# A change to a kernel

A Trainium2 kernel in raw Bass. Each change is traced through the code before it is run; then its result is given, and at the end why.

## The inputs

From the reference program:

~~~python
kernel_name = 'mk_early_fusion_d4_tok_img256_r4_555438'
~~~

The reference program's inputs, by name, type and shape:

~~~text
x: float32 [4, 1, 128, 512]
txt: float32 [4, 512, 64]
L0_tok_W: float32 [64, 64]
L0_tok_b: float32 [64]
L0_tok_pos_embed: float32 [1, 1024, 64]
L0_attn_Wq: float32 [64, 64]
L0_attn_bq: float32 [64]
L0_attn_Wk: float32 [64, 64]
L0_attn_bk: float32 [64]
L0_attn_Wv: float32 [64, 64]
L0_attn_bv: float32 [64]
L0_ffn_Wr: float32 [64, 8]
L0_ffn_br: float32 [8]
L0_ffn_W1: float32 [8, 64, 128]
L0_ffn_b1: float32 [8, 128]
L0_ffn_W2: float32 [8, 128, 64]
L0_ffn_b2: float32 [8, 64]
L0_ffn_gamma: float32 [64]
L0_ffn_beta: float32 [64]
L1_attn_w_qkv: float32 [192, 64]
L1_attn_b_qkv: float32 [192]
L1_attn_w_proj: float32 [64, 64]
L1_attn_b_proj: float32 [64]
L1_ffn_route_id: int32 [64]
L1_ffn_Wi: float32 [128, 64]
L1_ffn_bi: float32 [128]
L1_ffn_Wr: float32 [2, 16, 128, 128]
L1_ffn_br: float32 [2, 16, 128]
L1_ffn_Ws: float32 [2, 1, 128, 128]
L1_ffn_bs: float32 [2, 1, 128]
L1_ffn_Wo: float32 [64, 128]
L1_ffn_bo: float32 [64]
L2_attn_W: float32 [64, 64]
L2_attn_b: float32 [64]
L2_ffn_router_w: float32 [32, 64]
L2_ffn_router_b: float32 [32]
L2_ffn_W1: float32 [32, 64, 16]
L2_ffn_b1: float32 [32, 16]
L2_ffn_W2: float32 [32, 16, 64]
L2_ffn_b2: float32 [32, 64]
L3_attn_ln_gamma: float32 [64]
L3_attn_ln_beta: float32 [64]
L3_attn_Wq: float32 [64, 64]
L3_attn_bq: float32 [64]
L3_attn_Wk: float32 [64, 64]
L3_attn_bk: float32 [64]
L3_attn_Wv: float32 [64, 64]
L3_attn_bv: float32 [64]
L3_attn_Wpos: float32 [64, 64]
L3_attn_u_bias: float32 [4, 16]
L3_attn_v_bias: float32 [4, 16]
L3_attn_Wout: float32 [64, 64]
L3_attn_bout: float32 [64]
L3_ffn_ln1_w: float32 [64]
L3_ffn_ln2_w: float32 [64]
L3_ffn_wq: float32 [64, 64]
L3_ffn_wk: float32 [32, 64]
L3_ffn_wv: float32 [32, 64]
L3_ffn_wo: float32 [64, 64]
L3_ffn_router_w: float32 [8, 64]
L3_ffn_w1: float32 [8, 170, 64]
L3_ffn_w2: float32 [8, 64, 170]
L3_ffn_w3: float32 [8, 170, 64]
~~~

## The kernel

This version passes the check below. Parts that the changes do not touch are left out, as marked.

~~~python
import concourse.bass as bass
from concourse import mybir
from contextlib import ExitStack
import numpy as np
F32 = mybir.dt.float32
I32 = mybir.dt.int32
F32R = mybir.dt.float32r
BF16 = mybir.dt.bfloat16
ALU = mybir.AluOpType
ACT = mybir.ActivationFunctionType
AX = mybir.AxisListType
B, D, P = 4, 64, 128
NP_, NT = 1024, 512
S = NP_ + NT
T = S // P
TP = NP_ // P
NB = S // 512
# ... lines 18 to 23 left out
HEADS, DH = 4, 16
# ... lines 25 to 36 left out
SIGNALS = {
    "embed": {"weights_spread": 2, "rstd_ready": 2, "xt_copied": 3, "emb_psum": 1, "xt_psum": 3, "stack_psum": 6, "high_ready": 6, "low_ready": 6,
        "v_psum": 2, "vec_step": 13, "var_ready": 2, "normed": 1},
    "attn0": {"strips_ready": 12, "strips_copied": 12, "probs_ready": 24, "rows_summed": 12, "pt_by_act": 24, "scores_ready": 12, "pt_psum": 36, "ctx_ready": 12,
        "max_ready": 12, "pt_by_vec": 12, "vec_step": 12, "ctx_copied": 12},
    "mean0": {"rstd_ready": 2, "mean_psum": 1, "logit_psum": 1, "vec_step": 12, "var_ready": 2, "normed": 1,
        "mean_ready": 1},
    "route0": {"exp_out": 3, "vec_step": 33, "exp_in": 3},
    "moe0": {"rstd_ready": 4, "xt_copied": 3, "hid_ready": 6, "xt_psum": 3, "hid_psum": 6, "out_psum": 2,
        "vec_step": 43, "var_ready": 4, "normed": 1, "weights_ready": 1},
    "qkv1": {"weights_spread": 4, "rstd_ready": 2, "xt_copied": 3, "high_ready": 12, "xt_psum": 3, "stack_psum": 12,
        "v_psum": 2, "vec_step": 12, "var_ready": 2, "normed": 1, "low_ready": 12},
    "attn1": {"strips_ready": 24, "strips_copied": 24, "probs_ready": 48, "rows_summed": 24, "pt_by_act": 48, "scores_ready": 24, "pt_psum": 72, "ctx_ready": 24,
        "max_ready": 24, "pt_by_vec": 24, "vec_step": 24, "ctx_copied": 24},
    "moe1": {"rstd_ready": 2, "xt_copied": 6, "hid_ready": 3, "expert_ready": 8, "xt_psum": 6, "proj_psum": 2,
        "hid_psum": 3, "expert_psum": 8, "out_psum": 2, "bias_ready": 1, "vec_step": 15, "var_ready": 2, "normed": 1},
    "sim2": {"pool_step": 1, "rstd_ready": 3, "xt_copied": 6, "xt_psum": 6, "v_psum": 2, "vec_step": 17,
        "var_ready": 3, "normed": 2, "square_psum": 1},
    "attn2": {"moments_psum": 2, "deviation": 1, "var_ready": 1, "row_copied": 12, "counted": 60, "thresholds_ready": 16, "probs_ready": 12,
        "scores_ready": 12, "unsure_summed": 12, "pt_psum": 12, "pt_by_act": 12, "pt_by_vec": 7, "strips_ready": 12, "strips_copied": 12,
        "ctx_ready": 12, "vec_step": 222, "unsure_ready": 12, "sparse_ready": 12, "ctx_copied": 12},
    "moe2": {"rstd_ready": 2, "xt_copied": 6, "hid_ready": 12, "xt_psum": 6, "logit_psum": 1, "hid_psum": 12,
        "out_psum": 2, "vec_step": 18, "var_ready": 2, "normed": 2},
    "rel3a": {"pool_step": 8, "upper_cleared": 1, "rstd_ready": 4, "rot_used": 6, "xt_copied": 3, "qv_ready": 6,
        "content_ready": 6, "xt_psum": 3, "v_psum": 2, "q_psum": 6, "k_psum": 6, "rot_psum": 6, "vec_step": 27,
        "bias_ready": 1, "var_ready": 4, "normed": 1, "v_copied": 1, "k_copied": 6, "rot_ready": 6},
    "attn3a": {"strips_ready": 24, "strips_copied": 24, "queries_alone": 24, "probs_ready": 48, "rows_summed": 24, "pt_by_act": 48, "scores_ready": 24, "side_ready": 24,
        "pt_psum": 72, "ctx_ready": 24, "vec_step": 48, "side_read": 24, "max_ready": 24, "pt_by_vec": 24,
        "ctx_copied": 24},
    "rel3b": {"pool_step": 6, "rot_used": 6, "qv_ready": 6, "content_ready": 6, "q_psum": 6, "k_psum": 6,
        "rot_psum": 6, "k_copied": 6, "rot_ready": 6},
    "attn3b": {"strips_ready": 24, "strips_copied": 24, "queries_alone": 24, "probs_ready": 48, "rows_summed": 24, "pt_by_act": 48, "scores_ready": 24, "side_ready": 24,
        "pt_psum": 72, "ctx_ready": 24, "vec_step": 48, "side_read": 24, "max_ready": 24, "pt_by_vec": 24,
        "ctx_copied": 24},
# ... lines 71 to 79 stand in the diff
}
def const_layout():
    return [
        ("ident", P, P), ("mask_low", P, P), ("mask_line", P, P + 1),
        ("mean", P, P), ("half", P, 2 * T), ("iota8", P, 8), ("iota32", P, 32),
        ("tok_w", 65, D), ("pos", P, TP * D),
        ("q0", 65, D), ("k0", 65, D), ("v0", 65, D),
        ("wr0", 65, E0), ("w1_0", 65, E0 * F0), ("w2_0", P, E0 * D), ("b2_0", P, E0 * D), ("gamma0", P, D), ("beta0", P, D),
        ("q1", 65, D), ("k1", 65, D), ("v1", 65, D), ("proj1", 65, D),
        ("wi1", 65, HID1), ("ws1", P, 2 * HID1), ("bs1", P, 2), ("wo1", P, D), ("bo1", P, D),
        ("w2a", 65, D), ("rw2", 65, E2), ("w1_2", P, C2 * P), ("w2_2", P, C2 * D), ("b2_2", P, D),
        ("gamma3", P, D), ("beta3", P, D), ("wq3", 64, HEADS * 80), ("bq3", 80, HEADS), ("uv3", 80, HEADS),
        ("v3", 65, D), ("wk3", 65, HEADS * DH), ("wpos3", DH, HEADS * 2 * D), ("wout3", 65, D),
        ("rot_c", 64, S), ("rot_s", 64, S),
        ("rms1", P, D), ("rms2", P, D), ("wo4", 64, D),
        ("rt4", 64, E3), ("w2_4", HC3, E3 * 2 * D), ("w1_4", P, E3 * 2 * HC3), ("w3_4", P, E3 * 2 * HC3),
# ... lines 96 to 98 left out
CONST_AT = {}
# ... lines 100 to 106 left out
class Ledger:
# ... lines 108 to 115 left out
    def before(self, phase, name):
        phases = self.phases(phase)
        return sum(SIGNALS[p].get(name, 0) for p in phases[:phases.index(phase)])
# ... lines 119 to 132 left out
class Phase:
    def __init__(self, ledger, name):
        self.led, self.name, self.mine = ledger, name, {}
    def mark(self, name):
        self.mine[name] = self.mine.get(name, 0) + 1
        seen = self.led.seen.setdefault(self.name, {})
        seen[name] = seen.get(name, 0) + 1
        return self.led.sems[name], 1
    def after(self, name, k):
        return self.led.sems[name], self.led.before(self.name, name) + k
    def own(self, name):
        return self.after(name, self.mine[name])
# ... lines 145 to 147 left out
PLAN = [
    ["embed", "attn0", "mean0"],
    ["route0"],
    ["moe0", "qkv1", "attn1", "moe1", "sim2", "attn2", "moe2", "rel3a", "attn3a", "rel3b", "attn3b",
     "rope4", "attn4", "moe4"],
# ... lines 153 to 156 left out
def build(nc, consts, patches, txt, route, w_route, pe_low, pe_up, out):
    with ExitStack() as ctx:
# ... lines 159 to 168 left out
        ctxt = sb("ctxt", [P, T, D])
# ... lines 170 to 183 left out
        big = sb("big", [P, 4 * S])
        setup_in = big
        rope_t = sb("rope_t", [P, 2, T, DH])
        w_qkv4 = sb("w_qkv4", [P, P])
        row_max = sb("row_max", [P, NB, 16])
        ident_b = sb("ident_b", [P, P], BF16)
        future_b = sb("future_b", [P, P], BF16)
# ... lines 191 to 196 left out
        rinv = sb("rinv", [P, 48])
# ... lines 198 to 211 left out
        bias3 = sb("bias3", [80, HEADS])
# ... lines 213 to 215 left out
        ps = ctx.enter_context(nc.psum_tensor("ps", [P, 8, 512], F32))
        xp = qup[0:65, 0, 0:NP_]
        txt_in = qup[:, 1, 0:(T - TP) * D].rearrange("p (t d) -> p t d", d=D)
        prob = big[:, 0:2 * S].rearrange("p (s n) -> p s n", s=2)
        pt = big[:, 2 * S:4 * S].rearrange("p (s g n) -> p s g n", s=2, g=NB)
        hid = big[:, :].rearrange("p (c n) -> p c n", c=4)
        xt2 = qup[:, 0, :]
        xa = big[:, 0:S].rearrange("p (t n) -> p t n", n=P)
        work = qup[:, 0, :]
        twice = big[:, 0:2 * P].rearrange("p (w r d) -> p w r d", w=2, r=2)
        spread = big[:, 0:4 * P].rearrange("p (w h r d) -> p w h r d", w=2, h=2, r=4)
        sparse = work
        qt = qlo[:, 0, :]
        row_copy = (held[:, 0, :], held[:, 1, :], big[:, S:2 * S], big[:, 3 * S:4 * S], qlo[:, 1, :], qup[:, 1, :])
        qv = big[:, 0:2 * 512].rearrange("p (s n) -> p s n", s=2)
        rt1 = big[0:D, 1024:2048].rearrange("p (s n) -> p s n", s=2)
        rt2 = big[0:D, 2048:3072].rearrange("p (s n) -> p s n", s=2)
# ... lines 233 to 239 stand in the diff
        hh = big[0:HC3, 1024:1024 + 2048].rearrange("p (s c n) -> p s c n", s=2, c=2)
        moe_w = big[:, 4096:4096 + 512]
        xx = big[:, 4608:4608 + T * P].rearrange("p (t r d) -> p t r d", r=2, d=D)
        def K(name):
            rows, at, cols = CONST_AT[name]
            return cst[0:rows, at:at + cols]
        def W(name):
            _, at, cols = CONST_AT[name]
            return cst[:, at:at + cols]
        STACK_BANKS = (0, 1, 2, 3, 7)
        ident = K("ident")
        v4 = v[:, :, :].rearrange("p t (g d) -> p t g d", g=2)
        wsi = K("ws1").rearrange("p (l n) -> p l n", l=2)
        spare = ctxt[:, :, :].rearrange("p t d -> p (t d)")
        moments = spare[:, 0:D + 1]
        cur = spare[:, 80:80 + 2 * T].rearrange("p (k n) -> p k n", k=2)
# ... lines 256 to 279 left out
        def chain(ph, eng):
            def link(ins):
                ins.then_inc(*ph.mark("vec_step"))
                eng.wait_ge(*ph.own("vec_step"))
            return link
        def pool_chain(ph, pool):
            def link(ins):
                ins.then_inc(*ph.mark("pool_step"))
                pool.wait_ge(*ph.own("pool_step"))
            return link
        def bc(ap, shape):
            return ap.unsqueeze(2).to_broadcast(shape)
        def per_token(ap):
            return ap.unsqueeze(1).to_broadcast([P, T, D])
        def norm_vec(ph, dve, src, dst, n, centre=True, eps=LN_EPS):
            done = [0, 0]
            tiles_of = [slice(0, T // 2), slice(T // 2, T)]
            def in_turn(step):
                for k, t in enumerate(tiles_of):
                    if done[k]:
                        dve.wait_ge(*ph.after("vec_step", done[k]))
                    step(t).then_inc(*ph.mark("vec_step"))
                    done[k] = ph.mine["vec_step"]
# ... lines 303 to 312 left out
            for k, t in enumerate(tiles_of):
                dve.wait_ge(*ph.after("vec_step", done[k]))
                nc.vector.tensor_scalar(st[:, 3, t], st[:, 2, t], 1.0 / D, eps, ALU.mult, ALU.add)\
                    .then_inc(*ph.mark("var_ready"))
            for k, t in enumerate(tiles_of):
                dve.wait_ge(*ph.after("rstd_ready", 2 * n - 1 + k))
                nc.vector.tensor_tensor(dst[:, t, :], xc[:, t, :], each(st[:, 4, :], t), ALU.mult)\
                    .then_inc(*ph.mark("vec_step"))
            dve.wait_ge(*ph.own("vec_step"))
        def norm_pool(ph, pool, n):
            for k, t in enumerate((slice(0, T // 2), slice(T // 2, T))):
                pool.wait_ge(*ph.after("var_ready", 2 * n - 1 + k))
                nc.gpsimd.tensor_tensor(st[:, 4, t], st[:, 3, t], K("half")[:, t], ALU.pow).then_inc(*ph.mark("rstd_ready"))
                pool.wait_ge(*ph.own("rstd_ready"))
        def clear_upper(ph, pool):
            nc.gpsimd.memset(qlo[D:P, :, :], 0.0).then_inc(*ph.mark("pool_step"))
            pool.wait_ge(*ph.own("pool_step"))
        def ready_vec(ph, dve, name="normed"):
            nc.vector.tensor_copy(st[:, 15, 0:1], st[:, 4, 0:1]).then_inc(*ph.mark(name))
        def keep_clock(bank, n):
            for _ in range(n):
                nc.tensor.matmul(ps[:, bank, :], ident, K("pos"), start=True, stop=True)
        def transpose_pe(ph, src, banks, width=D):
            for t in range(T):
                ins = nc.tensor.transpose(ps[0:width, banks[t // 4], (t % 4) * P:(t % 4 + 1) * P], src[:, t, :], ident)
                if t % 4 == 3:
                    ins.then_inc(*ph.mark("xt_psum"))
        def transpose_act(ph, act, dst, banks, n0=0, width=D):
            for j in range(NB):
                act.wait_ge(*ph.after("xt_psum", n0 + j + 1))
                nc.scalar.copy(dst[0:width, 512 * j:512 * (j + 1)], ps[0:width, banks[j], :]).then_inc(*ph.mark("xt_copied"))
        def rows_pe(ph, w, src, banks, name, n=D):
# ... lines 345 to 353 left out
        def qkv_pe(ph, pe):
            keep_clock(1, 9)
# ... lines 356 to 358 left out
            for i, (w, j) in enumerate(qkv_blocks()):
# ... lines 360 to 363 left out
        def qkv_act(ph, act):
            transpose_act(ph, act, xt, [0, 1, 2])
            for i, (w, j) in enumerate(qkv_blocks()):
# ... lines 367 to 369 left out
        def qkv_vec(ph, dve):
            for i, (w, j) in enumerate(qkv_blocks()):
# ... lines 372 to 385 left out
        def stack_pool(ph, pool):
            for w, name in enumerate(("q1", "k1")):
                for hd in range(2):
                    nc.gpsimd.tensor_copy(spread[:, w, hd, :, :],
                                          W(name)[:, 32 * hd:32 * hd + 32].unsqueeze(1).to_broadcast([P, 4, 32]))\
                        .then_inc(*ph.mark("weights_spread"))
                    pool.wait_ge(*ph.own("weights_spread"))
        def stack_pe(ph, pe):
# ... lines 394 to 396 left out
            for i, (hd, j, w) in enumerate(stack_blocks()):
# ... lines 398 to 405 left out
        def stack_act(ph, act):
            transpose_act(ph, act, xt, [0, 1, 2])
            for i, (hd, j, w) in enumerate(stack_blocks()):
                act.wait_ge(*ph.after("stack_psum", i + 1))
                nc.scalar.activation((q_stack, k_stack)[w][:, hd, 512 * j:512 * (j + 1)].bitcast(F32R), ps[:, 3 + i % 5, :],
                                     ACT.Identity, scale=(float(32 ** -0.5), 1.0)[w]).then_inc(*ph.mark("high_ready"))
        def stack_vec(ph, dve):
            for i, (hd, j, w) in enumerate(stack_blocks()):
                dve.wait_ge(*ph.after("high_ready", i + 1))
                for a, b in (((64, 128),), ((32, 64), (96, 128)))[w]:
                    part = (q_stack, k_stack)[w][a:b, hd, 512 * j:512 * (j + 1)]
                    ins = nc.vector.scalar_tensor_tensor(part.bitcast(F32R), ps[a:b, 3 + i % 5, :],
                                                         (float(32 ** -0.5), 1.0)[w], part, ALU.mult, ALU.subtract)
# ... lines 419 to 426 left out
        def before_groups(kind, u):
            return sum(groups(kind, q) for _, q in units_of(kind)[:u])
# ... lines 429 to 432 left out
        def copied(kind, u, g):
            name = copier(kind, g)
            last = sum(copier(kind, i) == name for i in range(g + 1))
            return name, last + sum(copier(kind, i) == name for _, q in units_of(kind)[:u] for i in range(groups(kind, q)))
        def context_of(kind, hd):
            w = {"attn0": D, "attn1": 32, "attn2": D}.get(kind, DH)
# ... lines 439 to 443 left out
        def attn_pool(ph, pool, kind):
            for u, (hd, q) in enumerate(units_of(kind)):
                if kind.startswith("attn3"):
# ... lines 447 to 450 left out
                    pool.wait_ge(*ph.own("queries_alone"))
# ... lines 452 to 454 left out
        def sum_rows(ph, pool, u):
# ... lines 456 to 458 left out
            pool.wait_ge(*ph.own("rows_summed"))
        def attn_pe(ph, pe, kind):
            units = units_of(kind)
            def scores(u, j):
# ... lines 463 to 467 left out
                bank = ps[:, 3 * (u % 2) + j, :]
                lo, hi = 4 * j, min(4 * j + 4, tiles(kind, q))
                qs = slice(q * P, (q + 1) * P)
                if kind.startswith("attn3"):
                    s = hd % 2
                    cut = min(max(q, lo), hi)
                    parts = [(lo, cut, qlo, klo), (cut, hi, qup, kup)]
                    parts = [(a, b, qq, kk) for a, b, qq, kk in parts if a < b]
                    for a, b, qq, kk in parts:
                        ins = nc.tensor.matmul(bank[:, (a - lo) * P:(b - lo) * P], qq[:, s, qs], kk[:, s, a * P:b * P],
                                               start=True, stop=True)
                elif kind == "attn1":
                    ins = nc.tensor.matmul(bank, q_stack[:, hd, qs].bitcast(F32R), k_stack[:, hd, lo * P:hi * P].bitcast(F32R),
                                           start=True, stop=True)
                else:
                    for part in range(2):
                        ins = nc.tensor.matmul(bank, q_stack[:, 0, qs].bitcast(F32R), k_stack[:, part, lo * P:hi * P].bitcast(F32R),
                                               start=(part == 0), stop=(part == 1))
                if hi == tiles(kind, q):
# ... lines 487 to 506 left out
            def context(u):
# ... lines 508 to 514 left out
                at = {"attn0": 0, "attn1": 32 * hd}.get(kind, 32 * (hd // 2))
# ... lines 516 to 533 left out
            for u in range(len(units)):
                ahead = u + 2 < len(units)
# ... lines 536 to 549 left out
        def copy_group(ph, eng, kind, u, g, copy):
# ... lines 551 to 555 left out
            copy(pt[:, slot_of(kind, u), g, 0:n], turned_bank(kind, u, g)[:, 0:n]).then_inc(*ph.mark(copier(kind, g)))
        def attn_act(ph, act, kind):
# ... lines 558 to 570 left out
            for u in range(len(units)):
                for g in range(groups(kind, units[u][1])):
                    if copier(kind, g) == "pt_by_act":
                        copy_group(ph, act, kind, u, g, nc.scalar.copy)
                if u + 1 < len(units):
                    exps(u + 1)
        def attn_vec(ph, dve, kind, dest):
            units = units_of(kind)
            link = chain(ph, dve)
            def place_side(u):
# ... lines 581 to 589 left out
                dve.wait_ge(*ph.own("side_read"))
# ... lines 591 to 606 left out
            def give(u):
                hd, q = units[u]
                dve.wait_ge(*ph.after("rows_summed", u + 1))
                link(nc.vector.reciprocal(rinv[:, u:u + 1], rowsum[:, u:u + 1]))
                dve.wait_ge(*ph.after("ctx_ready", u + 1))
                dest(u, hd, q, context_of(kind, hd), rinv[:, u:u + 1]).then_inc(*ph.mark("ctx_copied"))
            for u in range(len(units)):
                copy_group(ph, dve, kind, u, 1, nc.vector.tensor_copy)
                if u > 0:
                    take(u - 1)
                    give(u - 1)
# ... lines 618 to 622 left out
            give(len(units) - 1)
# ... lines 624 to 627 left out
        def vec_copies(u):
            return sum(by_vec(i) for i in range(u))
        def counts_in(s):
            return [(s - k + 1, k) for k in (4, 3, 2, 1, 5) if 0 <= s - k + 1 < T]
        def counted_by(s):
            return sum(len(counts_in(i)) for i in range(s + 1))
# ... lines 634 to 637 left out
        def sparse_pe(ph, pe):
# ... lines 639 to 651 left out
            def turn(u):
# ... lines 653 to 656 left out
                for i in range(T):
                    ins = nc.tensor.transpose(ps[:, 3 + i // 4, (i % 4) * P:(i % 4 + 1) * P], prob[:, 0, i * P:(i + 1) * P], ident)
                ins.then_inc(*ph.mark("pt_psum"))
            def context(u):
# ... lines 661 to 664 left out
                for i in range(T):
                    ins = nc.tensor.matmul(ps[D * (i % 2):D * (i % 2) + D, 6, 0:P], v[:, i, :],
                                           pt[:, 0, i // 4, (i % 4) * P:(i % 4 + 1) * P],
                                           start=(i < 2), stop=(i >= T - 2), skip_group_check=True)
# ... lines 669 to 686 left out
        def sparse_act(ph, act):
            def copy_row(u):
# ... lines 689 to 691 left out
                nc.scalar.copy(row_copy[u % ROWS_HELD], ps[:, 0:NB, :].rearrange("p b n -> p (b n)")).then_inc(*ph.mark("row_copied"))
            def count(s, i):
                unit, k = counts_in(s)[i]
# ... lines 695 to 700 left out
                nc.scalar.activation(counted_out[n % 3], row_copy[unit % ROWS_HELD], ACT.Sign, scale=-1.0, bias=cur[:, 0, unit:unit + 1],
                                     accum_out=signs[:, unit:unit + 1]).then_inc(*ph.mark("counted"))
            def weigh(u):
                act.wait_ge(*ph.after("sparse_ready", u + 1))
                if u >= 1:
                    act.wait_ge(*ph.after("pt_psum", u))
                nc.scalar.activation(prob[:, 0, :], sparse, ACT.Exp, accum_out=rowsum[:, u:u + 1]).then_inc(*ph.mark("probs_ready"))
            def turned(u):
# ... lines 709 to 712 left out
                nc.scalar.copy(pt[:, 0, 0:g, :].rearrange("p g n -> p (g n)"), ps[:, 3:3 + g, :].rearrange("p b n -> p (b n)"))\
                    .then_inc(*ph.mark("pt_by_act"))
            copy_row(0)
            for s in slots():
# ... lines 717 to 723 left out
                if 0 <= s - PASSES < T:
                    weigh(s - PASSES)
                if s + 1 < T:
                    copy_row(s + 1)
        def sparse_vec(ph, dve, dest):
            link = chain(ph, dve)
            def start():
# ... lines 731 to 747 left out
                dve.wait_ge(*ph.own("thresholds_ready"))
            def move(s):
                a, b = moving(s)
                n = b - a
                at = slice(a, b)
                pair = [P, 2, n]
                dve.wait_ge(*ph.after("counted", counted_by(s) - (1 if s >= PASSES - 1 else 0)))
                link(nc.vector.tensor_scalar(cur[:, 1, at], signs[:, at], -1.0, float(S - 121), ALU.mult, ALU.add))
                nc.vector.tensor_tensor(masks[:, 0, at], cur[:, 1, at], cur[:, 1, at], ALU.mult)
                nc.vector.tensor_scalar(masks[:, 1, at], cur[:, 1, at], 0.0, None, ALU.is_ge)
                nc.vector.tensor_scalar(masks[:, 2, at], cur[:, 1, at], 0.0, None, ALU.is_lt)
                link(nc.vector.tensor_scalar(ends[:, :, 1, at], ends[:, :, 1, at], KEEP, None, ALU.mult))
                for w in range(2):
                    ins = nc.vector.copy_predicated(ends[:, w, :, at], masks[:, 1 + w, at].unsqueeze(1).to_broadcast(pair).bitcast(I32),
                                                    cur[:, :, at])
                link(ins)
                nc.vector.tensor_scalar(masks[:, 0, at], masks[:, 0, at], 7.5 ** 2, None, ALU.is_gt)
                nc.vector.tensor_tensor(steps[:, 0, at], ends[:, 0, 1, at], ends[:, 1, 1, at], ALU.subtract)
                link(nc.vector.tensor_tensor(steps[:, 2, at], ends[:, 1, 0, at], ends[:, 0, 0, at], ALU.subtract))
                link(nc.vector.reciprocal(steps[:, 1, at], steps[:, 0, at]))
                link(nc.vector.tensor_tensor(steps[:, 1, at], steps[:, 1, at], ends[:, 0, 1, at], ALU.mult))
                link(nc.vector.tensor_tensor(steps[:, 1, at], steps[:, 1, at], steps[:, 2, at], ALU.mult))
                link(nc.vector.tensor_tensor(steps[:, 1, at], steps[:, 1, at], ends[:, 0, 0, at], ALU.add))
                nc.vector.copy_predicated(cur[:, 0, at], masks[:, 0, at].bitcast(I32), steps[:, 1, at]).then_inc(*ph.mark("thresholds_ready"))
                dve.wait_ge(*ph.own("thresholds_ready"))
# ... lines 773 to 777 left out
            def finish(u, step):
# ... lines 779 to 782 left out
                else:
                    give(u)
            def select(u, s):
# ... lines 786 to 817 left out
                dve.wait_ge(*ph.own("sparse_ready"))
# ... lines 819 to 821 left out
            def give(u):
                dve.wait_ge(*ph.after("probs_ready", u + 1))
                link(nc.vector.reciprocal(rinv[:, u:u + 1], rowsum[:, u:u + 1]))
                dve.wait_ge(*ph.after("ctx_ready", u + 1))
                dest(u, 0, u, context_of("attn2", 0), rinv[:, u:u + 1]).then_inc(*ph.mark("ctx_copied"))
            start()
            for s in slots():
                last = s - PASSES + 1
                a, b = moving(s)
                if a < b:
                    move(s)
                if 0 <= last < T:
                    select(last, s)
                elif last >= T:
                    finish(last - 2, 0)
                    finish(last - 2, 1)
        def q4(e):
# ... lines 839 to 859 stand in the diff
                last = hi == q + 1
                ins = nc.tensor.matmul(bank, q4(hd)[:, q * P:(q + 1) * P].bitcast(F32R),
                                       k4(hd // 2)[:, lo * P:hi * P].bitcast(F32R), start=True, stop=not last,
                                       skip_group_check=True)
                if last:
# ... lines 865 to 995 stand in the diff
            def put(u, hd, q, o, r):
                return nc.vector.tensor_scalar(ctxt[:, q, w * hd:w * hd + w], o, r, None, ALU.mult)
            return put
        def top2_onehots(link, src, oh1, oh2, tmp, m, iota, shape):
            for oh, s in ((oh1, src), (oh2, tmp)):
                link(nc.vector.tensor_reduce(m, s, AX.X, ALU.max))
                link(nc.vector.tensor_tensor(oh, s, bc(m, shape), ALU.is_equal))
                link(nc.vector.tensor_tensor(oh, oh, iota, ALU.mult))
                link(nc.vector.tensor_reduce(m, oh, AX.X, ALU.max))
                link(nc.vector.tensor_tensor(oh, oh, bc(m, shape), ALU.is_equal))
                if oh is oh1 and oh2 is not None:
                    link(nc.vector.scalar_tensor_tensor(tmp, oh, -BIG, src, ALU.mult, ALU.add))
                if oh2 is None:
                    return
        block = ctx.enter_context(nc.Block())
# ... lines 1011 to 1059 left out
        def _(pool):
# ... lines 1061 to 1074 left out
            with pool.Fori(0, B) as b:
# ... lines 1076 to 1102 left out
                for half, name in enumerate(("rel3a", "rel3b")):
                    ph = Phase(led, name)
                    link = pool_chain(ph, pool)
                    if half == 0:
# ... lines 1107 to 1109 left out
                        pool.wait_ge(*ph.own("upper_cleared"))
                        norm_pool(ph, pool, 1)
                        norm_pool(ph, pool, 2)
                    for i in range(2 * NB):
# ... lines 1114 to 1120 left out
                        pool.wait_ge(*ph.own("rot_used"))
# ... lines 1122 to 1128 left out
                for rows, what in ((q_stack[64:P, :, :], 0.0), (q_more[64:P, :, :], 0.0), (k_stack[64:P, :, :], 1.0),
                                   (v4[:, :, :, DH:DH + 1], 1.0)):
                    nc.gpsimd.memset(rows, what).then_inc(*ph.mark("rows_cleared"))
                    pool.wait_ge(*ph.own("rows_cleared"))
                for j in range(NB):
                    ts = slice(4 * j, 4 * j + 4)
                    pool.wait_ge(*ph.after("low_ready", j + 1))
                    nc.gpsimd.tensor_copy(halves[:, ts, 0:HEADS, 2:4, :].rearrange("p t e w d -> p t e (w d)"),
                                          halves[:, ts, 0:HEADS, 0:2, :].rearrange("p t e w d -> p t e (w d)"))
                    nc.gpsimd.tensor_copy(halves[:, ts, HEADS:6, 2, :], halves[:, ts, HEADS:6, 1, :])
                    nc.gpsimd.tensor_copy(halves[:, ts, HEADS:6, 3, :], halves[:, ts, HEADS:6, 0, :])\
                        .then_inc(*ph.mark("spread_ready"))
                ph.leave(pool)
                Phase(led, "attn4").leave(pool)
# ... lines 1143 to 1147 left out
        def _(act):
# ... lines 1149 to 1158 left out
            for n in (1, 2):
                act.wait_ge(*ph.after("exp_in", n))
                nc.scalar.activation(r0[:, 1, :, :], r0[:, 0, :, :], ACT.Exp).then_inc(*ph.mark("exp_out"))
            act.wait_ge(*ph.after("exp_in", 3))
            nc.scalar.activation(r0s[:, 3, :], r0s[:, 2, :], ACT.Exp).then_inc(*ph.mark("exp_out"))
            ph.leave(act)
            led.end_pass(act, B + 1)
            with act.Fori(0, B) as b:
# ... lines 1167 to 1214 left out
                for half, name in enumerate(("rel3a", "rel3b")):
# ... lines 1216 to 1219 left out
                    for i in range(2 * NB):
                        s, j = i // NB, i % NB
                        hd = 2 * half + s
                        bank, cols = 4 * (i % 2), slice(512 * j, 512 * (j + 1))
# ... lines 1224 to 1226 left out
                        nc.scalar.activation(qv[0:DH, i % 2, :], ps[0:DH, bank, :], ACT.Identity,
                                             bias=bias3[0:DH, hd:hd + 1], scale=0.125).then_inc(*ph.mark("qv_ready"))
                        if half == 0 and i == 0:
                            act.wait_ge(*ph.after("upper_cleared", 1))
                        for content in (qlo, qup):
                            ins = nc.scalar.activation(content[64:80, s, cols], ps[64:80, bank, :], ACT.Identity,
                                                       bias=bias3[64:80, hd:hd + 1], scale=0.125)
# ... lines 1234 to 1241 left out
                for j in range(NB):
                    act.wait_ge(*ph.after("turned_ready", j + 1))
                    nc.scalar.copy(halves[:, 4 * j:4 * j + 4, :, 0, :].bitcast(F32R), turned[:, 4 * j:4 * j + 4, :, :])\
                        .then_inc(*ph.mark("high_ready"))
                for i in range(0, 6 * NB, 2):
                    j, e = i // 6, i % 6
                    act.wait_ge(*ph.after("stack_psum", i + 1))
                    dst = q4(e) if e < HEADS else k4(e - HEADS)
                    nc.scalar.activation(dst[0:64, 512 * j:512 * (j + 1)].bitcast(F32R), ps[0:64, STACK_BANKS[i % 5], :],
                                         ACT.Identity, scale=0.25 if e < HEADS else 1.0).then_inc(*ph.mark("stack_by_act"))
                ph.leave(act)
                ph = Phase(led, "attn4")
# ... lines 1254 to 1258 left out
                for j in range(NB):
                    nc.scalar.copy(x_high[:, 512 * j:512 * (j + 1)].bitcast(F32R), ps[:, j, :]).then_inc(*ph.mark("high_ready"))
                act.wait_ge(*ph.after("exp_in", 1))
                nc.scalar.activation(lg[:, 1, :], lg[:, 0, :], ACT.Exp).then_inc(*ph.mark("exp_out"))
# ... lines 1263 to 1270 left out
        def _(pe):
# ... lines 1272 to 1300 left out
            with pe.Fori(0, B) as b:
# ... lines 1302 to 1343 left out
                for layer in range(2):
# ... lines 1345 to 1348 left out
                    for j in range(NG // GPB):
                        bank = ps[:, 4 * layer + j, :]
                        w = GRP * GPB
                        nc.tensor.matmul(bank[:, 0:w], wsi[:, layer, :], hid[:, layer, w * j:w * (j + 1)], start=True, stop=False,
                                         skip_group_check=True)
                        for i in range(GPB):
                            g = GPB * j + i
                            ins = nc.tensor.matmul(bank[:, GRP * i:GRP * (i + 1)], rw[:, layer, g, 0:HID1],
                                                   hid[:, layer, GRP * g:GRP * (g + 1)], start=False, stop=(i == GPB - 1),
                                                   skip_group_check=True)
# ... lines 1359 to 1406 left out
                for half, name in enumerate(("rel3a", "rel3b")):
# ... lines 1408 to 1415 left out
                    def content(i):
                        s, j = i // NB, i % NB
                        hd = 2 * half + s
                        bank, cols = 4 * (i % 2), slice(512 * j, 512 * (j + 1))
# ... lines 1420 to 1424 left out
                        at = CONST_AT["wk3"][1] + DH * hd
# ... lines 1426 to 1428 left out
                    for i in range(2 * NB):
                        hd, bank = 2 * half + i // NB, 4 * (i % 2)
# ... lines 1431 to 1494 left out
                for n in range(NB * E3):
                    j, e = n // E3, n % E3
                    for c in range(2):
# ... lines 1498 to 1502 left out
                        for k, name in enumerate(("gate_psum", "up_psum")):
                            at = (k * E3 * 2 + 2 * e + c) * HC3
# ... lines 1505 to 1515 left out
        def _(dve):
# ... lines 1517 to 1526 left out
            at = 2 * S
# ... lines 1528 to 1608 left out
            with dve.Fori(0, B) as b:
# ... lines 1610 to 1627 left out
                dve.wait_ge(*ph.own("weights_ready"))
# ... lines 1629 to 1698 left out
                for half, name in enumerate(("rel3a", "rel3b")):
# ... lines 1700 to 1713 left out
                    for i in range(2 * NB):
                        s, j = i // NB, i % NB
                        bank, cols = 4 * (i % 2), slice(512 * j, 512 * (j + 1))
# ... lines 1717 to 1762 left out
                for i in range(1, 6 * NB, 2):
# ... lines 1764 to 1766 left out
                    nc.vector.tensor_scalar(dst[0:64, 512 * j:512 * (j + 1)].bitcast(F32R), ps[0:64, STACK_BANKS[i % 5], :],
                                            0.25 if e < HEADS else 1.0, None, ALU.mult).then_inc(*ph.mark("stack_by_vec"))
# ... lines 1769 to 1778 left out
                dve.wait_ge(*ph.own("proj_read"))
# ... lines 1780 to 1870 left out
    for hd in range(HEADS):
# ... lines 1872 to 1874 left out
def _layout(a):
# ... lines 1876 to 1909 left out
    for hd in range(HEADS):
# ... lines 1911 to 1937 left out
    for name, (rows, at, cols) in CONST_AT.items():
        assert c[name].shape == (rows, cols), (name, c[name].shape)
        part = c[name]
# ... lines 1941 to 1959 left out
~~~

## The check

Each version is built for the chip and then run in the instruction-level simulator with its race detector on. The run must end, and the outputs must be finite and agree with the reference within bounds. A version can fail by a data race, a semaphore race, a deadlock, NaN or inf, wrong values, a read of memory that it has not written, or a refusal by the build. The simulator fills memory that was never written with NaN and refuses most reads of bytes that still belong to an earlier tile.

## Change 1, to the kernel above

~~~diff
--- before.py
+++ after.py
@@ -71,9 +71,9 @@
     "rope4": {"rstd_ready": 4, "xt_copied": 6, "xt_psum": 6, "proj_psum": 2, "qkv_psum": 3, "turned_ready": 3,
         "high_ready": 3, "low_ready": 3, "spread_ready": 3, "stack_psum": 18, "stack_by_act": 9, "stack_by_vec": 9, "rows_cleared": 4,
         "vec_step": 24, "var_ready": 4, "normed": 1},
-    "attn4": {"part_ready": 96, "part_read": 96, "shift_ready": 3, "shift_psum": 3, "shift_by_act": 6, "shift_by_vec": 6,
-        "cross_psum": 48, "cross_done": 48, "sums_ready": 3, "sums_copied": 3, "turn_psum": 3, "ctx_written": 3,
-        "vec_step": 9},
+    "attn4": {"part_ready": 96, "part_read": 96, "shift_ready": 6, "shift_psum": 6, "shift_by_act": 24,
+        "cross_psum": 42, "cross_done": 42, "sums_ready": 6, "sums_copied": 6, "turn_psum": 6, "ctx_written": 6,
+        "vec_step": 18},
     "moe4": {"rstd_ready": 2, "xt_copied": 6, "high_ready": 3, "exp_out": 1, "silu_ready": 48, "xt_psum": 6,
         "proj_psum": 2, "logit_psum": 1, "gate_psum": 48, "up_psum": 48, "down_psum": 24, "proj_read": 1,
         "vec_step": 54, "var_ready": 2, "normed": 1, "low_ready": 3, "exp_in": 1, "gated": 48, "mixed": 12},
@@ -233,7 +233,7 @@
         turned = big[:, 0:T * 96].rearrange("p (t e d) -> p t e d", e=6, d=DH)
         crossed = big[:, T * 96:(T + 4) * 96].rearrange("p (t e d) -> p t e d", e=6, d=DH)
         halves = big[:, (T + 4) * 96:(5 * T + 4) * 96].rearrange("p (t e w d) -> p t e w d", e=6, w=4, d=DH)
-        weight = big[:, 0:8 * 512].rearrange("p (s n) -> p s n", s=8)
+        weight = big[:, 0:8 * 512].rearrange("p (s e n) -> p s e n", s=4, e=HEADS)
         sums = big[:, 8 * 512:9 * 512]
         shift = sq[:, 0:8, :].rearrange("p (t u) d -> p t (u d)", u=2)
         sg = big[0:HC3, 0:1024].rearrange("p (s n) -> p s n", s=2)
@@ -839,21 +839,23 @@
             return (q_stack, q_more)[e // 2][:, e % 2, :]
         def k4(g):
             return k_stack[:, g, :]
-        def parts4(jb):
-            return [(hd, 4 * jb + i, lo, min(lo + 4, 4 * jb + i + 1))
-                    for i in range(4) for hd in range(HEADS) for lo in range(0, 4 * jb + i + 1, 4)]
-        def parts_before(jb):
-            return sum(len(parts4(i)) for i in range(jb))
-        def steps4(jb):
-            return 4 * (jb + 1)
-        def cross_before(jb):
-            return sum(2 * steps4(i) for i in range(jb))
-        def reach(jb, kt):
-            return max(0, kt - 4 * jb) * P
+        seq4 = (1, 2, 3, 4, 5, 0)
+        half4 = 2 * P
+        def parts4(p):
+            return [(hd, 2 * seq4[p] + i, lo, min(lo + 4, 2 * seq4[p] + i + 1))
+                    for i in range(2) for hd in range(HEADS) for lo in range(0, 2 * seq4[p] + i + 1, 4)]
+        def parts_before(p):
+            return sum(len(parts4(i)) for i in range(p))
+        def steps4(p):
+            return 2 * (seq4[p] + 1)
+        def cross_before(p):
+            return sum(steps4(i) for i in range(p))
+        def reach(p, kt):
+            return max(0, kt - 2 * seq4[p]) * P
         def causal_pe(ph, pe):
-            def part(jb, i):
-                hd, q, lo, hi = parts4(jb)[i]
-                n = parts_before(jb) + i
+            def part(p, i):
+                hd, q, lo, hi = parts4(p)[i]
+                n = parts_before(p) + i
                 if n >= 2:
                     pe.wait_ge(*ph.after("part_read", n - 1))
                 bank = ps[:, 5 + n % 2, 0:(hi - lo) * P]
@@ -865,131 +867,144 @@
                     ins = nc.tensor.matmul(bank[:, (q - lo) * P:(q - lo + 1) * P], ident_b[:, :], future_b[:, :],
                                            start=False, stop=True, skip_group_check=True)
                 ins.then_inc(*ph.mark("part_ready"))
-            def shifts(jb):
-                pe.wait_ge(*ph.after("shift_ready", jb + 1))
-                if jb >= 2:
-                    pe.wait_ge(*ph.after("ctx_written", jb - 1))
-                for i in range(4):
-                    ins = nc.tensor.matmul(ps[:, 4, i * P:(i + 1) * P], shift[:, i, :], ident, start=True, stop=True)
+            def shifts(p):
+                pe.wait_ge(*ph.after("shift_ready", p + 1))
+                if p >= 1:
+                    pe.wait_ge(*ph.after("shift_by_act", HEADS * p))
+                for i in range(2):
+                    ins = nc.tensor.matmul(ps[:, 4, i * P:(i + 1) * P], shift[:, i, :], ident, start=True, stop=True,
+                                           skip_group_check=True)
                 ins.then_inc(*ph.mark("shift_psum"))
-            def cross(jb, kt, g):
-                m = cross_before(jb) + 2 * kt + g
-                off = reach(jb, kt)
-                if kt == 0 and g == 0:
-                    pe.wait_ge(*ph.after("shift_by_act", 2 * (jb + 1)))
-                    pe.wait_ge(*ph.after("shift_by_vec", 2 * (jb + 1)))
+            def cross(p, kt):
+                m = cross_before(p) + kt
+                off = reach(p, kt)
+                if kt == 0:
+                    pe.wait_ge(*ph.after("shift_by_act", HEADS * (p + 1)))
                 if m >= 2:
                     pe.wait_ge(*ph.after("cross_done", m - 1))
-                edge = kt >= 4 * jb
+                edge = kt >= 2 * seq4[p]
+                for hd in range(HEADS):
+                    at = half4 * (hd % 2) + off
+                    bank = ps[:, 2 * (m % 2) + hd // 2, :]
+                    ins = nc.tensor.matmul(bank[:, at:at + half4 - off], k4(hd // 2)[:, kt * P:(kt + 1) * P].bitcast(F32R),
+                                           q4(hd)[:, half4 * seq4[p] + off:half4 * (seq4[p] + 1)].bitcast(F32R),
+                                           start=True, stop=not edge, skip_group_check=True)
+                    if edge:
+                        ins = nc.tensor.matmul(bank[:, at:at + P], future_b[:, :], ident_b[:, :], start=False, stop=True,
+                                               skip_group_check=True)
+                ins.then_inc(*ph.mark("cross_psum"))
+            def weigh(p, kt):
+                m = cross_before(p) + kt
+                off = reach(p, kt)
+                if kt == 0 and p >= 1:
+                    pe.wait_ge(*ph.after("sums_copied", p))
+                pe.wait_ge(*ph.after("cross_done", m + 1))
+                for hd in range(HEADS):
+                    ins = nc.tensor.matmul(ps[32 * hd:32 * hd + 32, 7, off:half4], v4[:, kt, hd // 2, :],
+                                           weight[:, m % 4, hd, off:half4], start=(kt == 0), stop=(kt == steps4(p) - 1),
+                                           skip_group_check=True)
+                if kt == steps4(p) - 1:
+                    ins.then_inc(*ph.mark("sums_ready"))
+            def turn_back(p):
+                pe.wait_ge(*ph.after("sums_copied", p + 1))
+                if p >= 1:
+                    pe.wait_ge(*ph.after("ctx_written", p))
                 for i in range(2):
-                    bank = ps[:, 2 * (m % 2) + i, :]
-                    ins = nc.tensor.matmul(bank[:, off:512], k4(g)[:, kt * P:(kt + 1) * P].bitcast(F32R),
-                                           q4(2 * g + i)[:, 512 * jb + off:512 * (jb + 1)].bitcast(F32R),
-                                           start=True, stop=not edge, skip_group_check=True)
-                for i in range(2 if edge else 0):
-                    bank = ps[:, 2 * (m % 2) + i, :]
-                    ins = nc.tensor.matmul(bank[:, off:off + P], future_b[:, :], ident_b[:, :], start=False, stop=True,
-                                           skip_group_check=True)
-                ins.then_inc(*ph.mark("cross_psum"))
-            def weigh(jb, kt):
-                m = cross_before(jb) + 2 * kt
-                off = reach(jb, kt)
-                if kt == 0 and jb >= 1:
-                    pe.wait_ge(*ph.after("sums_copied", jb))
-                pe.wait_ge(*ph.after("cross_done", m + 2))
-                for hd in range(HEADS):
-                    ins = nc.tensor.matmul(ps[32 * hd:32 * hd + 32, 7, off:512], v4[:, kt, hd // 2, :],
-                                           weight[:, 2 * (m % 4) + hd, off:512], start=(kt == 0), stop=(kt == steps4(jb) - 1))
-                if kt == steps4(jb) - 1:
-                    ins.then_inc(*ph.mark("sums_ready"))
-            def turn_back(jb):
-                pe.wait_ge(*ph.after("sums_copied", jb + 1))
-                if jb >= 1:
-                    pe.wait_ge(*ph.after("ctx_written", jb))
-                if jb + 1 < NB:
-                    pe.wait_ge(*ph.after("shift_by_act", 2 * (jb + 2)))
-                    pe.wait_ge(*ph.after("shift_by_vec", 2 * (jb + 2)))
-                for i in range(4):
-                    ins = nc.tensor.transpose(ps[:, 4, i * P:(i + 1) * P], sums[:, i * P:(i + 1) * P], ident)
+                    ins = nc.tensor.transpose(ps[:, 4, half4 + i * P:half4 + (i + 1) * P],
+                                              sums[:, half4 * (p % 2) + i * P:half4 * (p % 2) + (i + 1) * P], ident)
                 ins.then_inc(*ph.mark("turn_psum"))
+            def first_parts(p):
+                if p < len(seq4):
+                    part(p, 0)
+                    part(p, 1)
             for i in range(len(parts4(0))):
                 part(0, i)
-            keep_clock(7, 4)
+            keep_clock(7, 2)
+            first_parts(1)
             shifts(0)
-            for jb in range(NB):
-                ahead = len(parts4(jb + 1)) if jb + 1 < NB else 0
-                def parts_until(third):
-                    for i in range(ahead * (third - 1) // (3 * steps4(jb)), ahead * third // (3 * steps4(jb))):
-                        part(jb + 1, i)
-                for kt in range(steps4(jb)):
-                    cross(jb, kt, 0)
-                    parts_until(3 * kt + 1)
-                    cross(jb, kt, 1)
-                    if kt == 0 and jb > 0:
-                        turn_back(jb - 1)
-                    parts_until(3 * kt + 2)
+            for p in range(len(seq4)):
+                rest = len(parts4(p + 1)) - 2 if p + 1 < len(seq4) else 0
+                for kt in range(steps4(p)):
+                    cross(p, kt)
+                    begin, end = 2 + rest * kt // steps4(p), 2 + rest * (kt + 1) // steps4(p)
+                    middle = (begin + end) // 2
+                    for i in range(begin, middle):
+                        part(p + 1, i)
+                    if kt == steps4(p) - 1 and p + 1 < len(seq4):
+                        for i in range(middle, end):
+                            part(p + 1, i)
+                        first_parts(p + 2)
+                        shifts(p + 1)
                     if kt > 0:
-                        weigh(jb, kt - 1)
-                    parts_until(3 * kt + 3)
-                weigh(jb, steps4(jb) - 1)
-                if jb + 1 < NB:
-                    shifts(jb + 1)
-            turn_back(NB - 1)
+                        weigh(p, kt - 1)
+                    elif p > 0:
+                        weigh(p - 1, steps4(p - 1) - 1)
+                    if kt == 1 and p > 0:
+                        turn_back(p - 1)
+                    if kt < steps4(p) - 1:
+                        for i in range(middle, end):
+                            part(p + 1, i)
+            weigh(len(seq4) - 1, steps4(len(seq4) - 1) - 1)
+            turn_back(len(seq4) - 1)
         def causal_act(ph, act):
-            def shift_rows(jb):
-                act.wait_ge(*ph.after("shift_psum", jb + 1))
-                for hd in (0, 1):
-                    nc.scalar.copy(q4(hd)[64:66, 512 * jb:512 * (jb + 1)].bitcast(F32R), ps[32 * hd:32 * hd + 2, 4, :])\
-                        .then_inc(*ph.mark("shift_by_act"))
+            def shift_rows(p):
+                act.wait_ge(*ph.after("shift_psum", p + 1))
+                for hd in range(HEADS):
+                    nc.scalar.copy(q4(hd)[64:66, half4 * seq4[p]:half4 * (seq4[p] + 1)].bitcast(F32R),
+                                   ps[32 * hd:32 * hd + 2, 4, 0:half4]).then_inc(*ph.mark("shift_by_act"))
+            def copy_sums(p):
+                act.wait_ge(*ph.after("sums_ready", p + 1))
+                if p >= 2:
+                    act.wait_ge(*ph.after("turn_psum", p - 1))
+                at = half4 * (p % 2)
+                nc.scalar.copy(sums[:, at:at + half4], ps[:, 7, 0:half4]).then_inc(*ph.mark("sums_copied"))
             shift_rows(0)
-            for jb in range(NB):
-                for kt in range(steps4(jb)):
-                    off = reach(jb, kt)
-                    for g in range(2):
-                        m = cross_before(jb) + 2 * kt + g
-                        act.wait_ge(*ph.after("cross_psum", m + 1))
-                        nc.scalar.activation(weight[:, 2 * (m % 4):2 * (m % 4) + 2, off:512],
-                                             ps[:, 2 * (m % 2):2 * (m % 2) + 2, off:512], ACT.Exp)\
-                            .then_inc(*ph.mark("cross_done"))
-                if jb + 1 < NB:
-                    shift_rows(jb + 1)
-                act.wait_ge(*ph.after("sums_ready", jb + 1))
-                if jb >= 1:
-                    act.wait_ge(*ph.after("turn_psum", jb))
-                nc.scalar.copy(sums, ps[:, 7, :]).then_inc(*ph.mark("sums_copied"))
+            for p in range(len(seq4)):
+                for kt in range(steps4(p)):
+                    if kt == steps4(p) - 1 and p + 1 < len(seq4):
+                        shift_rows(p + 1)
+                    m = cross_before(p) + kt
+                    off = reach(p, kt)
+                    act.wait_ge(*ph.after("cross_psum", m + 1))
+                    nc.scalar.activation(weight[:, m % 4, :, off:half4],
+                                         ps[:, 2 * (m % 2):2 * (m % 2) + 2, :].rearrange("p b (e n) -> p (b e) n", e=2)[:, :, off:half4],
+                                         ACT.Exp).then_inc(*ph.mark("cross_done"))
+                    if kt == 0 and p > 0:
+                        copy_sums(p - 1)
+            copy_sums(len(seq4) - 1)
         def causal_vec(ph, dve):
             link = chain(ph, dve)
-            def give(jb):
-                dve.wait_ge(*ph.after("turn_psum", jb + 1))
-                out4 = ps[:, 4, :].rearrange("p (t e d) -> p t e d", t=4, e=HEADS)
-                scale = rinv[:, 0:16].rearrange("p (t e) -> p t e", e=HEADS)
+            def give(p):
+                dve.wait_ge(*ph.after("turn_psum", p + 1))
+                out4 = ps[:, 4, half4:2 * half4].rearrange("p (t e d) -> p t e d", t=2, e=HEADS)
+                scale = rinv[:, 0:8].rearrange("p (t e) -> p t e", e=HEADS)
                 link(nc.vector.reciprocal(scale, out4[:, :, :, DH]))
-                nc.vector.tensor_tensor(ctxt[:, 4 * jb:4 * jb + 4, :].rearrange("p t (e d) -> p t e d", e=HEADS),
-                                        out4[:, :, :, 0:DH], scale.unsqueeze(3).to_broadcast([P, 4, HEADS, DH]), ALU.mult)\
+                nc.vector.tensor_tensor(ctxt[:, 2 * seq4[p]:2 * seq4[p] + 2, :].rearrange("p t (e d) -> p t e d", e=HEADS),
+                                        out4[:, :, :, 0:DH], scale.unsqueeze(3).to_broadcast([P, 2, HEADS, DH]), ALU.mult)\
                     .then_inc(*ph.mark("ctx_written"))
-            for jb in range(NB):
-                for i, (hd, q, lo, hi) in enumerate(parts4(jb)):
-                    n = parts_before(jb) + i
+            for p in range(len(seq4)):
+                if p >= 1:
+                    dve.wait_ge(*ph.own("shift_ready"))
+                for i, (hd, q, lo, hi) in enumerate(parts4(p)):
+                    if i == 7 and p >= 2:
+                        give(p - 2)
+                    n = parts_before(p) + i
                     dve.wait_ge(*ph.after("part_ready", n + 1))
-                    unit = 4 * (q % 4) + hd
+                    unit = 4 * (q % 2) + hd
                     nc.vector.tensor_reduce(row_max[:, lo // 4, unit:unit + 1], ps[:, 5 + n % 2, 0:(hi - lo) * P], AX.X, ALU.max)\
                         .then_inc(*ph.mark("part_read"))
                 dve.wait_ge(*ph.own("part_read"))
-                for i in range(1, jb + 1):
-                    link(nc.vector.tensor_tensor(row_max[:, 0, :], row_max[:, 0, :], row_max[:, i, :], ALU.max))
-                if jb >= 1:
-                    dve.wait_ge(*ph.after("shift_psum", jb))
-                pair = shift[:, :, :].rearrange("p t (e c) -> p (t e) c", e=HEADS)
-                link(nc.vector.tensor_scalar(pair[:, :, 0].bitcast(F32R), row_max[:, 0, :], -1.0, None, ALU.mult))
-                nc.vector.scalar_tensor_tensor(pair[:, :, 1].bitcast(F32R), row_max[:, 0, :], -1.0, pair[:, :, 0],
+                top = row_max[:, 0, 0:8]
+                for i in range(1, (2 * seq4[p] + 5) // 4):
+                    link(nc.vector.tensor_tensor(top, top, row_max[:, i, 0:8], ALU.max))
+                if p >= 1:
+                    dve.wait_ge(*ph.after("shift_psum", p))
+                pair = shift[:, 0:2, :].rearrange("p t (e c) -> p (t e) c", e=HEADS)
+                link(nc.vector.tensor_scalar(pair[:, :, 0].bitcast(F32R), top, -1.0, None, ALU.mult))
+                nc.vector.scalar_tensor_tensor(pair[:, :, 1].bitcast(F32R), top, -1.0, pair[:, :, 0],
                                                ALU.mult, ALU.subtract).then_inc(*ph.mark("shift_ready"))
-                dve.wait_ge(*ph.after("shift_psum", jb + 1))
-                for hd in (2, 3):
-                    nc.vector.tensor_copy(q4(hd)[64:66, 512 * jb:512 * (jb + 1)].bitcast(F32R), ps[32 * hd:32 * hd + 2, 4, :])\
-                        .then_inc(*ph.mark("shift_by_vec"))
-                if jb >= 1:
-                    give(jb - 1)
-            give(NB - 1)
+            give(len(seq4) - 2)
+            give(len(seq4) - 1)
         def add_to_h(u, hd, q, o, r):
             return nc.vector.scalar_tensor_tensor(h[:, q, :], o, r, h[:, q, :], ALU.mult, ALU.add)
         def to_ctxt(w):
~~~

### Trace

1. Hunks in order.
- SIGNALS "attn4": counts for six passes; `shift_by_vec` dropped.
- `weight` becomes [P, 4, 4, 256] over the same 4096 columns of `big`.
- Helpers: `seq4`, `half4` = 256, two query tiles per pass.
- `shifts`: bank 4 columns 0:256, waits on `shift_by_act` in place of `ctx_written`.
- `cross`: four heads, two per bank, banks 0-3.
- `weigh`: bank 7 columns off:256.
- `turn_back`: bank 4 columns 256:512, `shift_by_*` waits removed, `sums` halved by p % 2.
- PE loop reordered.
- `causal_act`: four shift copies, `copy_sums`.
- `causal_vec`: `give(p - 2)` at part 7, `top`, vector shift copies removed.

2. Counts. Query tiles per pass are (2,3), (4,5), (6,7), (8,9), (10,11), (0,1). Blocks per tile are q // 4 + 1, so parts are 8, 16, 16, 24, 24, 8, in all 96; `parts_before` is 0, 8, 24, 40, 64, 88. Steps are 4, 6, 8, 10, 12, 2, in all 42; `cross_before` is 0, 4, 10, 18, 28, 40. `shift_by_act` is 4 × 6 = 24. `vec_step`: the max loop runs to (2·seq+5)//4 = 1, 2, 2, 3, 3, 1, giving 0+1+1+2+2+0 = 6 links, plus 6 for `pair[:, :, 0]` and 6 in `give`: 18. `give` runs for p−2 = 0..3 (every pass has a part 7), then 4 and 5: 6. All agree with SIGNALS.

3. Are unwritten `row_max` cells read? Both tiles of a pass have the same number of blocks, so `row_max[:, i, 0:8]` is written for all eight units at each i that the loop reads. The new `dve.wait_ge(*ph.own("shift_ready"))` keeps the next pass's reduces behind the last read of `top`.

4. Written-bits in `cross`. Heads 0 and 1 share a bank. Head 0 writes with `start=True`, its mask matmul follows at once with `start=False` and adds; then head 1's `start=True` clears the bank's bits, not the data, and head 0's group is already complete. The Trainium skill, "PSUM — Partial Sum Buffer", states that the first-matmul flag clears bits only. For p=0, kt=3: off = 128, at = 128 or 384, widths 128 on both operands. The Exp reads `(b e)` = head order, columns off:256, all written. In `weigh` each head owns one quadrant of bank 7 and starts at kt = 0 with off = 0, so the accumulation is whole.

5. Banks 0-3, `weight`, bank 7, `sums`. `cross` m waits `cross_done` m−1, the Exp of m−2 on the same banks. Exp m overwrites the slot read by weigh of m−4; PE issues that weigh after cross m−3 and before cross m, and the Trainium skill, "TensorE: Matmul & The Clock Gate", states that matmuls finish in program order, so `cross_psum` m+1 covers it. `weigh(p, 0)` waits `sums_copied` p; `copy_sums` waits `sums_ready` p+1 and `turn_psum` p−1 for its half. These close.

6. Does the order deadlock? PE: parts 0-7, parts 8 and 9 (waits `part_read` 7, 8), `shifts(0)`. At the last kt of p, PE issues `cross(p, last)`, the remaining parts, `first_parts(p+2)`, `shifts(p+1)`; ACT waits in `shift_rows(p+1)` before Exp of the last kt. `shifts(p+1)` needs only DVE's `shift_ready` and the earlier `shift_by_act` 4(p+1), and `weigh(p, last−1)` needs the Exp issued before `shift_rows`. `give(p−2)` sits before read 7 of pass p and needs `turn_back(p−2)`, issued at kt=1 of pass p−1. By then PE has issued, for p=2: rest 14, steps 6, kt=0 parts 2-3, kt=1 first half part 4. p=3: rest 22, steps 8, kt=1 begin 4, end 7, part 4. p=4: rest 22, steps 10, part 4. p=5: rest 6, steps 12, kt=1 begin 2, end 3, none. None of these needs read 7. No cycle.

7. Bank 4 now holds shifts in columns 0:256 and turned sums in 256:512. The Trainium skill, "PSUM — Partial Sum Buffer", states that two engines on one bank and quadrant collide even at disjoint columns, reads against reads included. Four users need ordering: `shifts`, `shift_rows`, `turn_back`, `give`.

8. `turn_back(p−1)` against `shift_rows`. The old waits are gone, but `cross(p, 0)` waits `shift_by_act` 4(p+1) earlier on PE, so `shift_rows(p)` has finished. `shift_rows(p+1)` waits `shift_psum` p+2, raised by a later matmul. For the final `turn_back(5)`, the same wait in `cross(5, 0)` holds. Ordered both ways.

9. `shifts(p+1)` against `give`. The `ctx_written` wait is removed. `shifts(2)` waits `shift_ready` 3. On DVE `give(0)` lies inside pass 2: the reciprocal is linked, but the `tensor_tensor` that reads bank 4 only raises `ctx_written` 1. DVE then issues reduces 7-15, waits own `part_read`, runs linked ops, and raises `shift_ready` 3. The printed lines hold no wait on `ctx_written` 1 before `shifts(2)`: PE first waits for it in `turn_back(1)`, at kt=1 of pass 2, after `shifts(2)`. So the read is ordered before the matmul and before `shift_rows(2)` only through the completion of later DVE instructions. The DVE queue is strict FIFO, and nine reduces with waits on `part_ready` and `part_read` intervene. The bytes are disjoint, and the hazard is a read finishing before a later instruction on the same in-order datapath completes. The Trainium skill warns about same-engine read-after-write, which is not this case; it gives no explicit completion order for DVE. The chain very probably holds, without a dedicated wait.

10. The other direction: can `give(p−2)` start while `shifts(p−1)` or `shift_rows(p−1)` runs? It waits `turn_psum` p−1, from `turn_back(p−2)`, which step 8 places after `shift_rows(p−1)`. At the end, `give(4)` waits `turn_psum` 5, raised after `shift_rows(5)`; `turn_back(5)` waits `ctx_written` 5; `give(5)` waits `turn_psum` 6. `turn_back(4)` waits `ctx_written` 4, from `give(3)` in pass 5. Each pair has a wait.

11. Remaining places. `rinv[:, 0:8]` is rewritten by `give(5)` after `turn_psum` 6, which follows `ctx_written` 5, so the earlier read is done. `shift` is rewritten after `shift_psum` p. `shift_rows(p+1)` writes rows 64:66 of q columns of pass p+1, while PE has issued `first_parts(p+2)` on other columns, and parts of p+1 were all read before `shift_ready`. The ACT copies now start at partitions 64 and 96 of PSUM, quadrant starts, fp32. Lines 861-864 hold the bank and first matmul of `part`, unchanged. `keep_clock(7, 2)` precedes every `weigh` on PE.

12. Weighing. Counts match, no cycle appears, accumulation groups are intact and all reads have writers. The riskiest new access is the `shifts(p+1)` write to bank 4 after the read in `give(p−1)`; it is closed by `pe.wait_ge(*ph.after("shift_ready", p + 1))` through later DVE completions, with disjoint columns. Should that chain not count, the fault would be a bank conflict. The forecast is a pass.

Verdict before the run: it passes the check (chance of passing: 77 in 100).

### Result

The version passed the check. It also gave the right result on a Trainium2 chip.

## Why change 1 passed

A near version failed with a data race:

~~~text
PsumBankConflict: PSUM bank conflict (core 0): PE WRITE(ps) and the earlier Activation READ(ps) both use PSUM bank 7, partitions 0-31, and nothing orders them: the earlier instruction is Activation instruction #775 and engine PE is only synchronized with Activation instructions through #774.
Prior Instruction I-2895 : ACT TensorCopy wait:S[sums_ready]>=1 out=[dt.float32@big_set+4096:[[6144, 128], [1, 256]]] in=[dt.float32@ps_set+3584:[[4096, 128], [1, 256]]]  update:S[sums_copied]++1
[cut]
~~~

From that version to this one:

~~~diff
--- before.py
+++ after.py
@@ -897,10 +897,9 @@
                 m = cross_before(p) + kt
                 off = reach(p, kt)
-                at = half4 * (p % 2)
-                if kt == 0 and p >= 2:
-                    pe.wait_ge(*ph.after("sums_copied", p - 1))
+                if kt == 0 and p >= 1:
+                    pe.wait_ge(*ph.after("sums_copied", p))
                 pe.wait_ge(*ph.after("cross_done", m + 1))
                 for hd in range(HEADS):
-                    ins = nc.tensor.matmul(ps[32 * hd:32 * hd + 32, 7, at + off:at + half4], v4[:, kt, hd // 2, :],
+                    ins = nc.tensor.matmul(ps[32 * hd:32 * hd + 32, 7, off:half4], v4[:, kt, hd // 2, :],
                                            weight[:, m % 4, hd, off:half4], start=(kt == 0), stop=(kt == steps4(p) - 1),
                                            skip_group_check=True)
@@ -959,5 +958,5 @@
                     act.wait_ge(*ph.after("turn_psum", p - 1))
                 at = half4 * (p % 2)
-                nc.scalar.copy(sums[:, at:at + half4], ps[:, 7, at:at + half4]).then_inc(*ph.mark("sums_copied"))
+                nc.scalar.copy(sums[:, at:at + half4], ps[:, 7, 0:half4]).then_inc(*ph.mark("sums_copied"))
             shift_rows(0)
             for p in range(len(seq4)):
~~~

The most exposed place is PSUM bank 7, which `weigh` writes on PE while `copy_sums` reads it on ScalarE.

The near version split the bank by `half4 * (p % 2)` and waited only `if kt == 0 and p >= 2`. ScalarE issues `copy_sums(0)` after the Exp with m = 4, which raises `cross_done` 5. `weigh(1, 0)` has m = 4 and waits for `cross_done` 5, so PE knows ScalarE only up to that Exp. This fits the message: the read is Activation #775, waiting `sums_ready>=1` and reading offset 3584 (7 × 512, columns 0:256), and PE is synchronized through #774. The message cuts off the PE write; it is likely `weigh(1, 0)`, head 0, columns 256:512, partitions 0-31.

The deciding rule comes from the Trainium skill, "PSUM — Partial Sum Buffer": two engines on one bank and quadrant collide even at disjoint columns. The message agrees.

This version, like the kernel before the change, has `if kt == 0 and p >= 1:` with `pe.wait_ge(*ph.after("sums_copied", p))`, so pass p starts writing after the copy of pass p − 1 completes. `sums_ready` p + 1 orders the other direction.

Bank 4 is also shared by halves. There `shifts(p + 1)` follows `give(p - 1)` only through signals that later DVE instructions raise, `shift_ready` among them.

The trace in hindsight. Step 5 named the deciding line, "`weigh(p, 0)` waits `sums_copied` p", though in one clause; step 12 ranked bank 4 as riskier, while the near version failed on bank 7. Steps 7 to 10 ordered the bank 4 users.

Step 11 is false, by the kernel's numbering, in "Lines 861-864 hold the bank and first matmul": the bank line is line 859, the last context line of the earlier hunk, and lines 861-864 hold the first matmul and `if last:`. Its point, that they are unchanged, stands. The counts of steps 2 and 6 recount correctly.

The result settles step 9's doubt for the checker: it accepted the chain through later DVE instructions. The chip run gave right values but does not prove that order on every schedule. Step 9 rested partly on likelihood.

To carry over. When a change lets TensorE and ScalarE or VectorE use two column halves of one PSUM bank, check that each write still waits for the latest read of that bank and quadrant, not only for the read of its own half.
